# A change to a kernel

A Trainium2 kernel in Tile for eight cores. Each change is traced through the code before it is run; then its result is given, and at the end why.

## The inputs

From the reference program:

~~~python
kernel_name = 'mk_adaln_d1_jaxref_r4_538580'
~~~

The reference program's inputs, by name, type and shape, before any split over the cores:

~~~text
L0_attn_x: bfloat16 [16, 512, 256]
L0_attn_ln1_g: bfloat16 [256]
L0_attn_ln1_b: bfloat16 [256]
L0_attn_ln2_g: bfloat16 [256]
L0_attn_ln2_b: bfloat16 [256]
L0_attn_W_qkv: bfloat16 [256, 768]
L0_attn_W_O: bfloat16 [256, 256]
L0_attn_b_O: bfloat16 [256]
L0_attn_W_ug: bfloat16 [256, 384]
L0_attn_b_ug: bfloat16 [384]
L0_attn_B_w: bfloat16 [256, 128]
L0_attn_A: bfloat16 [128]
L0_attn_C_w: bfloat16 [128, 256]
L0_attn_mlp_W1: bfloat16 [256, 1024]
L0_attn_mlp_b1: bfloat16 [1024]
L0_attn_mlp_W2: bfloat16 [1024, 256]
L0_attn_mlp_b2: bfloat16 [256]
L0_ffn_gate_w: bfloat16 [256, 8]
L0_ffn_dense_1_w: bfloat16 [8, 1024, 256]
L0_ffn_dense_1_b: bfloat16 [8, 1024]
L0_ffn_dense_2_w: bfloat16 [8, 256, 512]
L0_ffn_dense_2_b: bfloat16 [8, 256]
L0_c: bfloat16 [16, 256]
L0_wmod: bfloat16 [256, 1536]
~~~

## The kernel

This version passes the check below. Parts that the changes do not touch are left out, as marked.

~~~python
import contextlib
import concourse.bass as bass
from concourse import mybir
from concourse.libnrt import (
    PhysicalAddress, TRN2_NUM_CORES_PER_NODE, get_dma_mask_from_physical, logical_to_physical_core_id)
AX = ("core_a", "core_b", "hbm")
ACT = mybir.ActivationFunctionType
ALU = mybir.AluOpType
XX = mybir.AxisListType.X
BF = mybir.dt.bfloat16
F32 = mybir.dt.float32
I32 = mybir.dt.int32
U32 = mybir.dt.uint32
D = 256
NT = 8
CAP = 384
G1 = 128
G2 = CAP - G1
ROWS = 1024
PW = 130
NEG = -1.0e30
PIECES = ((0, 1), (1, 1), (2, 2), (4, 2), (6, 2))
NP = len(PIECES)
EPS = 1e-5
def input_shard_spec():
    return {"L0_attn_x": (AX, None, None), "L0_c": (AX, None)}
def kernel(tc, ins, outs):
    nc = tc.nc
    P = lambda n: ins["L0_attn_" + n]
    Q = lambda n: ins["L0_ffn_" + n]
    x, out = P("x"), outs[0]
    pid = nc.sync.partition_id()
    dsp = nc.dram_tensor("dispatch_rows", [8 * ROWS, PW], I32)
    yrt = nc.dram_tensor("returned_rows", [2 * 1024, D], BF)
# ... lines 35 to 40 left out
    ):
        def sc_tile(n=1024, dt=F32):
            return pssc.tile([128, n], dt, name="sc")
        def sm_tile(n=512, dt=F32):
            return pssm.tile([128, n], dt, name="sm")
        p1 = phs.enter_context(tc.sbuf_pool(name="ph1", bufs=1))
        wp = phs.enter_context(tc.sbuf_pool(name="work1", bufs=2))
        p0 = contextlib.ExitStack()
        pz = p0.enter_context(tc.sbuf_pool(name="ph0", bufs=1))
        xs = p1.tile([128, NT, D], BF, name="xs")
        rowc = cp.tile([4, 128], BF, name="rowc")
        rowa = cp.tile([4, 128], BF, name="rowa")
        mhalf = cp.tile([128, 8], F32, name="mhalf")
        nc.gpsimd.memset(mhalf[:], -0.5)
        ident = cp.tile([128, 128], BF, name="ident")
        nc.vector.memset(ident[:], 0.0)
        nc.gpsimd.affine_select(out=ident[:], in_=ident[:], compare_op=ALU.not_equal, fill=1.0, base=0,
                                pattern=[[-1, 128]], channel_multiplier=1)
        warm = cp.tile([128, 8], F32, name="warm")
        nc.scalar.activation(out=warm[:], in_=mhalf[:], func=ACT.Tanh)
        rowb = cp.tile([14, 128], BF, name="rowb")
        def load_row(eng, dst, r, ap, n):
            eng.dma_start(out=dst[r:r + n, :], in_=ap)
        load_row(nc.sync, rowc, 0, ins["L0_c"].rearrange("b (k p) -> (b k) p", p=128), 4)
        nc.sync.dma_start(out=xs[:, 0:4, :], in_=x[0].rearrange("(t p) d -> p t d", p=128))
        wmod = pz.tile([128, 2, 1536], BF, name="wmod")
        wmv = ins["L0_wmod"].rearrange("(k p) n -> p k n", p=128)
        nc.scalar.dma_start(out=wmod[:, :, 0:512], in_=wmv[:, :, 0:512])
        wqkv = p1.tile([128, 2, 768], BF, name="wqkv")
        nc.scalar.dma_start(out=wqkv[:], in_=P("W_qkv").rearrange("(k p) n -> p k n", p=128))
        load_row(nc.sync, rowa, 0, P("ln1_g").rearrange("(k p) -> k p", p=128), 2)
        load_row(nc.sync, rowa, 2, P("ln1_b").rearrange("(k p) -> k p", p=128), 2)
        nc.sync.dma_start(out=xs[:, 4:8, :], in_=x[1].rearrange("(t p) d -> p t d", p=128))
        rowloads = [(0, P("ln2_g"), 2), (2, P("ln2_b"), 2), (4, P("b_ug")[0:128], 1), (5, P("A"), 1), (6, P("mlp_b1"), 8)]
        for r, ap, n in rowloads:
            load_row(nc.sync, rowb, r, ap.rearrange("(k p) -> k p", p=128), n)
        i_c, i_g1, i_b1 = 0, 4, 6
        i_g2, i_b2, i_bu, i_A, i_m1 = 8, 10, 12, 13, 14
        bw = p1.tile([128, 2, 128], BF, name="bw")
        nc.sync.dma_start(out=bw[:], in_=P("B_w").rearrange("(k p) n -> p k n", p=128))
        wug = p1.tile([128, 2, 384], BF, name="wug")
        nc.sync.dma_start(out=wug[:], in_=P("W_ug").rearrange("(k p) n -> p k n", p=128))
        nc.sync.dma_start(out=wmod[:, :, 512:1536], in_=wmv[:, :, 512:1536])
        w1m = p1.tile([128, 2, 1024], BF, name="w1m")
        nc.sync.dma_start(out=w1m[:], in_=P("mlp_W1").rearrange("(k p) n -> p k n", p=128))
        w2m = p1.tile([128, 8, D], BF, name="w2m")
        nc.sync.dma_start(out=w2m[:], in_=P("mlp_W2").rearrange("(k p) n -> p k n", p=128))
        wo = p1.tile([128, 2, D], BF, name="wo")
        nc.sync.dma_start(out=wo[:], in_=P("W_O").rearrange("(k p) n -> p k n", p=128))
        cw = p1.tile([128, D], BF, name="cw")
        nc.sync.dma_start(out=cw[:], in_=P("C_w")[:, :])
        rb = p1.tile([128, 3, D], BF, name="rb")
        nc.vector.memset(rb[:], 0.0)
        nc.sync.dma_start(out=rb[0:1, 1, :], in_=P("b_ug")[128:384].rearrange("(a n) -> a n", a=1))
        nc.sync.dma_start(out=rb[0:1, 0, :], in_=P("b_O").rearrange("(a n) -> a n", a=1))
        nc.sync.dma_start(out=rb[0:1, 2, :], in_=P("mlp_b2").rearrange("(a n) -> a n", a=1))
        gw = cp.tile([128, 2, 8], BF, name="gw")
        nc.sync.dma_start(out=gw[:], in_=Q("gate_w").rearrange("(k p) n -> p k n", p=128))
        b2r = cp.tile([128, D], BF, name="b2r")
        nc.vector.memset(b2r[:], 0.0)
        nc.sync.dma_start(out=b2r[0:8, :], in_=Q("dense_2_b")[:, :])
        b1r = cp.tile([128, 1024], BF, name="b1r")
        nc.vector.memset(b1r[:], 0.0)
        nc.sync.dma_start(out=b1r[0:8, :], in_=Q("dense_1_b")[:, :])
        b1n = p1.tile([32, 256], BF, name="b1n")
        nc.sync.dma_start(out=b1n[:], in_=Q("dense_1_b").rearrange("e (c n) -> (e c) n", c=4))
        w1t = [bp.tile([128, 2, 2, 512], BF, name=f"w1t{e}") for e in range(8)]
        w2t = [bp.tile([128, 4, D], BF, name=f"w2t{e}") for e in range(8)]
        for e in range(8):
            v1 = Q("dense_1_w")[e].rearrange("(f two) d -> two f d", two=2)
            for gv in range(2):
                nc.sync.dma_start_transpose(out=w1t[e][:, :, gv, :], in_=v1[gv])
            nc.sync.dma_start_transpose(out=w2t[e][:], in_=Q("dense_2_w")[e])
        xnT = p1.tile([128, 2, 64 + 1024], BF, name="xnT")
        nc.vector.memset(xnT[:, :, 0:64], 0.0)
        wq = p1.tile([128, 2, 2, 4, 4, 32], BF, name="wq")
        nc.gpsimd.memset(wq[:].rearrange("p a b c d e -> p (a b c d e)"), 0.0)
        kone_b = cp.tile([2, 4, 32], BF, name="kone_b")
        nc.vector.memset(kone_b[:], 0.0)
        nc.vector.memset(kone_b[:, :, 16:17], 1.0)
        mq = p1.tile([128, 4, 128], BF, name="mq")
        nc.vector.memset(mq[:], 0.0)
        mk = p1.tile([128, 8, 64], BF, name="mk")
        nc.vector.memset(mk[:], 0.0)
        kT = p1.tile([128, 4, 64 + 1024], BF, name="kT")
        nc.vector.memset(kT[:, :, 0:64], 0.0)
        mts = [p1.tile([128, 4, 4, 32], BF, name=f"mt{i}") for i in range(2)]
        for m in mts:
            nc.vector.memset(m[:].rearrange("p a b c -> p (a b c)"), 0.0)
        va = p1.tile([128, 2, 8, 16, 17], BF, name="va")
        nc.vector.memset(va[:, :, :, :, 16:17], 1.0)
        ones = cp.tile([128, 128], BF, name="ones")
        nc.vector.memset(ones[:], 1.0)
        vec = cp.tile([128, 22], F32, name="vec")
        tps = sm_tile(1024, BF)
        nc.tensor.transpose(tps[:, 0:4], rowc[:], ident[0:4, 0:4])
        ch = cp.tile([128, 4], F32, name="ch")
        nc.scalar.mul(ch[:], tps[:, 0:4], 0.5)
        tpk = sm_tile(1024, BF)
        nc.tensor.transpose(tpk[:, 0:2], kone_b[:].rearrange("p a b -> p (a b)"), ident[0:2, 0:2])
        kone = cp.tile([128, 1], F32, name="kone")
        nc.scalar.copy(kone[:], tpk[:, 0:1])
        th_ = cp.tile([128, 4], F32, name="th_")
        nc.scalar.activation(out=th_[:], in_=ch[:], func=ACT.Tanh)
        scb = pz.tile([128, 2, 4, 128], BF, name="scb")
        for i in range(4):
            nc.scalar.activation(out=scb[:, 0, i, :], in_=th_[:, i:i + 1].broadcast_to([128, 128]), func=ACT.Identity,
                                 scale=ch[:, i:i + 1], bias=ch[:, i:i + 1])
        mod0 = pz.tile([128, 2, 2 * D], F32, name="mod0")
        mod = p1.tile([128, 2, 3 * D], F32, name="mod")
        def modulate(b, n):
            pm = sm_tile()
            i = 0
            for hl in range(2 if n else 1):
                for k in range(2):
                    nc.tensor.matmul(pm[:], scb[:, hl, 2 * b + k, :], wmod[:, k, n * 512:(n + 1) * 512], start=(i == 0), stop=(i == (3 if n else 1)))
                    i += 1
            return pm
        def clamp_gate(dst, src):
            ab = wp.tile([128, D], F32, name="fa", bufs=4)
            nc.scalar.copy(dst, src)
            nc.scalar.activation(out=ab[:], in_=dst, func=ACT.Abs)
            nc.gpsimd.tensor_scalar(out=dst, in0=dst, scalar1=0.0, scalar2=2.0, op0=ALU.is_ge, op1=ALU.mult)
            nc.gpsimd.tensor_scalar(out=dst, in0=dst, scalar1=-1.0, scalar2=None, op0=ALU.add)
            nc.gpsimd.tensor_scalar(out=ab[:], in0=ab[:], scalar1=0.25, scalar2=None, op0=ALU.max)
            nc.gpsimd.tensor_tensor(out=dst, in0=dst, in1=ab[:], op=ALU.mult)
# ... lines 167 to 176 left out
        def ln_stats(src, n):
            st = wp.tile([128, n, 6], F32, name="st")
            mv = wp.tile([128, n, 2], F32, name="mv", bufs=4)
            rstd = wp.tile([128, n], F32, name="rstd", bufs=4)
            for i in range(n):
                nc.vector.bn_stats(out=st[:, i, :], in_=src(i))
                nc.vector.bn_aggr(out=mv[:, i, :], in_=st[:, i, :])
            nc.vector.tensor_scalar(out=rstd[:], in0=mv[:, :, 1], scalar1=EPS, scalar2=None, op0=ALU.add)
            with tc.high_priority():
                pows.append(nc.gpsimd.tensor_tensor(out=rstd[:], in0=rstd[:], in1=mhalf[:, 0:n], op=ALU.pow))
            return mv[:, :, 0], rstd
        def ada(out_, src, mean, rstd, scale, shift):
            t_ = wp.tile([128, D], F32, name="fa", bufs=4)
            nc.vector.scalar_tensor_tensor(out=t_[:], in0=src, scalar=mean, in1=scale, op0=ALU.subtract, op1=ALU.mult)
            nc.vector.scalar_tensor_tensor(out=out_, in0=t_[:], scalar=rstd, in1=shift, op0=ALU.mult, op1=ALU.add)
        hbf = p1.tile([128, NT, D], BF, name="hbf")
        qT = p1.tile([128, 4, 1024], BF, name="qT")
        stT = p1.tile([128, 1024], BF, name="stT")
        oT = p1.tile([128, 2, 1024], BF, name="oT")
        xo = bp.tile([128, NT, D], F32, name="xo")
        x1 = xo
        h2T = p1.tile([128, 2, 1024], BF, name="h2T")
        lg = cp.tile([128, NT, 8], F32, name="lg")
        mall = cp.tile([128, NT, 8], BF, name="mall")
        gbk = cp.tile([128, 2, D], F32, name="gbk")
        scatters = []
        ln1 = []
        def front_ln(b):
# ... lines 205 to 213 left out
            for i in range(4):
                mean, rstd = second_[i // 2]
                xh1 = wp.tile([128, D], BF, name="xb", bufs=3)
# ... lines 217 to 249 left out
        abc = p1.tile([128, 512], F32, name="abc")
        dr = p1.tile([128, 512], F32, name="dr")
        with tc.issue_after(pows[3].ins):
            nc.gpsimd.tensor_copy(abc[:], vec[:, i_A:i_A + 1].broadcast_to([128, 512]))
        def front_qk(b, gs):
            c0 = 512 * b
            rhs = lambda k: xnT[:, k, 64 + c0:64 + c0 + 512]
            for g in gs:
                pq = sc_tile()
                for qk in range(2):
                    for k in range(2):
                        nc.tensor.matmul(pq[:, 512 * qk:512 * qk + 512], wq[:, qk, k, g].rearrange("p a b -> p (a b)"), rhs(k), start=(k == 0), stop=(k == 1))
                nc.scalar.mul(qT[:, g, c0:c0 + 512], pq[:, 0:512], 0.25)
                nc.scalar.activation(out=kT[:, g, 64 + c0:64 + c0 + 512], in_=pq[:, 512:1024], func=ACT.Identity, bias=kone[:], scale=1.0)
        def front_v(b, pars=(0, 1)):
            c0 = 512 * b
            for par in pars:
                pvv = sc_tile()
                for s in range(4):
                    a = c0 + 128 * s + 64 * par
                    for k in range(2):
                        nc.tensor.matmul(pvv[:, 256 * s:256 * s + 256], xnT[:, k, a:a + 128], wqkv[:, k, 512:768], start=(k == 0), stop=(k == 1))
                nc.scalar.copy(
                    va[:, par, 4 * b:4 * b + 4, :, 0:16], pvv[:].rearrange("p (s h d) -> p s h d", s=4, h=16))
        def front_ssm(b):
            c0 = 512 * b
            rhs = lambda k: xnT[:, k, 64 + c0:64 + c0 + 512]
            pd = sm_tile()
            for k in range(2):
                nc.tensor.matmul(pd[:], bw[:, k, :], rhs(k), start=(k == 0), stop=False)
            for k in range(2):
                nc.tensor.matmul(pd[:], wug[:, k, 0:128], rhs(k), start=False, stop=(k == 1))
            nc.scalar.activation(out=dr[:], in_=pd[:], func=ACT.Identity, bias=vec[:, i_bu:i_bu + 1], scale=1.0)
            nc.vector.tensor_tensor_scan(out=stT[:, c0:c0 + 512], data0=abc[:], data1=dr[:], initial=0.0, op0=ALU.mult, op1=ALU.add)
        osbs = [p1.tile([128, 4, 16, 16], BF, name=f"osb{b}") for b in range(2)]
# ... lines 285 to 303 left out
        def attn_sub(b, g):
            c0 = 512 * b
            mt = mts[g % 2]
            pt = sm_tile(1024, BF)
            for w in range(4):
                nc.tensor.transpose(pt[:, w * 128:(w + 1) * 128], mt[:, w].rearrange("p a b -> p (a b)"), ident[:])
            nc.vector.tensor_tensor(out=qT[:, g, c0:c0 + 512], in0=qT[:, g, c0:c0 + 512], in1=pt[:, 0:512], op=ALU.add)
        exs, pos, last_exp = {}, {}, []
        def attn_exp(b, g, jp):
# ... lines 313 to 325 left out
            ex = exs[jp] = wp.tile([128, 1024], BF, name="ex", bufs=3)
            last_exp.append(nc.scalar.activation(out=ex[:], in_=ps[:], func=ACT.Exp))
        def attn_pv(b, g, jp):
# ... lines 329 to 340 left out
            if jp == 1:
                rc = wp.tile([128, 4, 4, 1], F32, name="rc")
# ... lines 343 to 345 left out
        wo2 = p1.tile([128, 2, 2, D], BF, name="wo2")
        cw2 = p1.tile([128, 2, D], BF, name="cw2")
        bo2 = p1.tile([128, 2, D], BF, name="bo2")
        def prep_mix():
            with tc.issue_after(pows[7].ins):
                prep_mix_()
        def prep_mix_():
            for i in range(2):
                nc.gpsimd.tensor_scalar(out=wo2[:, :, i, :], in0=wo[:], scalar1=0.5, scalar2=None, op0=ALU.mult)
            nc.gpsimd.tensor_scalar(out=cw2[:, 0, :], in0=cw[:], scalar1=-0.5, scalar2=None, op0=ALU.mult)
            nc.gpsimd.tensor_scalar(out=cw2[:, 1, :], in0=cw[:], scalar1=0.5, scalar2=None, op0=ALU.mult)
            for i in range(2):
                nc.gpsimd.tensor_scalar(out=bo2[:, i, :], in0=rb[:, 0, :], scalar1=0.5, scalar2=None, op0=ALU.mult)
            sc_ = cp.tile([128, 4], F32, name="sc_")
            nc.vector.scalar_tensor_tensor(out=sc_[:], in0=th_[:], scalar=1.0, in1=ch[:], op0=ALU.add, op1=ALU.mult)
            nc.vector.tensor_tensor(out=scb[:, 1], in0=sc_[:].unsqueeze(2).broadcast_to([128, 4, 128]), in1=scb[:, 0], op=ALU.subtract)
        def prep_mod(b, n):
            with tc.issue_after(pows[7].ins):
                pm = modulate(b, n)
                if n == 1:
                    nc.scalar.copy(sb[:, b, :], pm[:, 256:512])
                    clamp_gate(ga[:, b, :], pm[:, 0:256])
                else:
                    nc.scalar.activation(out=cb[:, b, :], in_=pm[:, 0:256], func=ACT.Copy, bias=1.0)
                    clamp_gate(gbk[:, b, :], pm[:, 256:512])
        def prep_route():
            with tc.issue_after(pows[7].ins):
                prep_route_()
        def prep_route_():
            pf = p1.tile([128, PW], I32, name="pf")
            nc.vector.memset(pf[:], 0)
            nc.vector.memset(pf[:, 128:129], 1 << 20)
            nc.sync.dma_start(out=dsp[:, :].rearrange("(p r) c -> p r c", p=128),
                              in_=pf[:].unsqueeze(1).broadcast_to([128, 64, PW]))
            nc.gpsimd.affine_select(out=tri[:], in_=ones[:, 0:128], compare_op=ALU.is_gt, fill=0.0, base=0,
                                    pattern=[[1, 128]], channel_multiplier=-1)
            nc.gpsimd.iota(iot8[:], pattern=[[1, 8]], base=0, channel_multiplier=0, allow_small_or_imprecise_dtypes=True)
            nc.gpsimd.iota(bas8[:], pattern=[[ROWS, 8]], base=0, channel_multiplier=0, allow_small_or_imprecise_dtypes=True)
            nc.gpsimd.iota(idv[:], pattern=[[128, NT], [1024, 2]], base=0, channel_multiplier=1)
            nc.gpsimd.affine_select(out=sel[:], in_=ones[:, :].unsqueeze(1).broadcast_to([128, 8, 128]), compare_op=ALU.is_equal, fill=0.0, base=0,
                                    pattern=[[-1, 8], [0, 128]], channel_multiplier=1)
            tpb = sm_tile(1024, BF)
            nc.tensor.transpose(tpb[:, 64:96], b1n[:].rearrange("a (f two) -> a two f", two=2)[:, 1, :], ident[0:32, 0:32])
            nc.vector.tensor_scalar(out=bvp[:].rearrange("p a b -> p (a b)"), in0=tpb[:, 64:96], scalar1=1.0, scalar2=None, op0=ALU.add)
            for b in range(2):
                nc.gpsimd.tensor_copy(xrs[b][:, :, :, 128:129], idv[:, 4 * b:4 * b + 4, :].unsqueeze(3))
        tri = cp.tile([128, 128], BF, name="tri")
        iot8 = cp.tile([128, 8], F32, name="iot8")
        bas8 = cp.tile([128, 8], F32, name="bas8")
        idv = cp.tile([128, NT, 2], I32, name="idv")
        bas = [bas8, cp.tile([128, 8], F32, name="bas1")]
        full = cp.tile([128, 1], I32, name="full")
        sel = cp.tile([128, 8, 128], BF, name="sel")
        bvp = cp.tile([128, 8, 4], F32, name="bvp")
        xrs = [p1.tile([128, 4, 2, PW], I32, name=f"xr{b}") for b in range(2)]
        def mix_o(b, ks=(0, 1)):
            c0 = 512 * b
            for k in ks:
                pt = sm_tile(1024, BF)
                for w in range(4):
                    nc.tensor.transpose(pt[:, w * 128:(w + 1) * 128], osbs[b][:, w, 8 * k:8 * k + 8, :].rearrange("p a b -> p (a b)"), ident[:])
                if b == 0 or k == 0:
                    nc.vector.tensor_copy(oT[:, k, c0:c0 + 512], pt[:, 0:512])
                else:
                    nc.scalar.copy(oT[:, k, c0:c0 + 512], pt[:, 0:512])
        def mix(b, tiles=range(4)):
            t0, c0 = 4 * b, 512 * b
            for i in tiles:
                tk = c0 + 128 * i
                ps = sc_tile()
                pg, pa = ps[:, 0:256], ps[:, 512:1024]
                for k in range(2):
                    nc.tensor.matmul(pg, xnT[:, k, 64 + tk:64 + tk + 128], wug[:, k, 128:384], start=(k == 0), stop=False)
                nc.tensor.matmul(pg, ones[:], rb[:, 1, :], start=False, stop=True)
                for k in range(2):
                    nc.tensor.matmul(pa, oT[:, k, tk:tk + 128], wo2[:, k].rearrange("p a b -> p (a b)"), start=(k == 0), stop=False, skip_group_check=True)
                nc.tensor.matmul(pa, stT[:, tk:tk + 128], cw2[:].rearrange("p a b -> p (a b)"), start=False, stop=False, skip_group_check=True)
                nc.tensor.matmul(ps[:, 768:1024], ident[:], hbf[:, t0 + i, :], start=False, stop=False, skip_group_check=True)
                nc.tensor.matmul(pa, ones[:], bo2[:].rearrange("p a b -> p (a b)"), start=False, stop=True, skip_group_check=True)
                th = wp.tile([128, D], F32, name="fa", bufs=4)
                nc.scalar.activation(out=th[:], in_=pg, func=ACT.Tanh, scale=0.5)
                nc.vector.tensor_tensor(out=th[:], in0=ps[:, 512:768], in1=th[:], op=ALU.mult)
                nc.vector.tensor_tensor(out=x1[:, t0 + i, :], in0=ps[:, 768:1024], in1=th[:], op=ALU.add)
        s1 = [t[:].rearrange("p (a d) -> p a d", a=2) for t in (abc, dr)]
        def mix_pre(b, tiles):
            t0, c0 = 4 * b, 512 * b
            for i in tiles:
                tk = c0 + 128 * i
                ps = sc_tile()
                pg, pa = ps[:, 0:256], ps[:, 512:1024]
                for k in range(2):
                    nc.tensor.matmul(pg, xnT[:, k, 64 + tk:64 + tk + 128], wug[:, k, 128:384], start=(k == 0), stop=False)
                nc.tensor.matmul(pg, ones[:], rb[:, 1, :], start=False, stop=True)
                nc.tensor.matmul(pa, stT[:, tk:tk + 128], cw2[:].rearrange("p a b -> p (a b)"), start=True, stop=False, skip_group_check=True)
                nc.tensor.matmul(ps[:, 768:1024], ident[:], hbf[:, t0 + i, :], start=False, stop=False, skip_group_check=True)
                nc.tensor.matmul(pa, ones[:], bo2[:].rearrange("p a b -> p (a b)"), start=False, stop=True, skip_group_check=True)
                nc.scalar.activation(out=s1[i // 2][:, i % 2, :], in_=pg, func=ACT.Tanh, scale=0.5)
                th = wp.tile([128, D], F32, name="fa", bufs=4)
                nc.vector.tensor_tensor(out=th[:], in0=ps[:, 512:768], in1=s1[i // 2][:, i % 2, :], op=ALU.mult)
                nc.vector.tensor_tensor(out=x1[:, t0 + i, :], in0=ps[:, 768:1024], in1=th[:], op=ALU.add)
                nc.gpsimd.tensor_scalar(out=s1[i // 2][:, i % 2, :], in0=s1[i // 2][:, i % 2, :], scalar1=1.0, scalar2=None, op0=ALU.add)
        def mix_fin(b):
            t0, c0 = 4 * b, 512 * b
            ps = sc_tile()
            for i in range(4):
                for k in range(2):
                    nc.tensor.matmul(ps[:, 256 * i:256 * i + 256], oT[:, k, c0 + 128 * i:c0 + 128 * i + 128], wo2[:, k, 0, :], start=(k == 0), stop=(k == 1), skip_group_check=True)
            for h in range(2):
                a = wp.tile([128, 2, D], F32, name="x2")
                nc.vector.tensor_tensor(out=a[:], in0=ps[:, 512 * h:512 * h + 512].rearrange("p (a d) -> p a d", a=2), in1=s1[h], op=ALU.mult)
                xv = x1[:, t0 + 2 * h:t0 + 2 * h + 2, :]
                nc.vector.tensor_tensor(out=xv, in0=a[:], in1=xv, op=ALU.add)
        def ln2(b):
# ... lines 459 to 461 left out
            nm2 = wp.tile([128, 4], F32, name="nm2")
            nc.vector.scalar_tensor_tensor(out=nm2[:], in0=mean, scalar=-1.0, in1=rstd[:], op0=ALU.mult, op1=ALU.mult)
            for i in range(4):
                xh2 = wp.tile([128, D], BF, name="xb", bufs=3)
# ... lines 466 to 478 left out
        hid = p1.tile([128, 8, 512], BF, name="hid")
        def mlp1(b, cs):
            c0 = 512 * b
            for c2 in cs:
                ph = sc_tile()
                for cc in range(2):
                    c = 2 * c2 + cc
                    for k in range(2):
                        nc.tensor.matmul(ph[:, 512 * cc:512 * cc + 512], w1m[:, k, c * 128:(c + 1) * 128], h2T[:, k, c0:c0 + 512], start=(k == 0), stop=(k == 1))
                for cc in range(2):
                    c = 2 * c2 + cc
                    nc.scalar.activation(out=hid[:, c, :], in_=ph[:, 512 * cc:512 * cc + 512], func=ACT.Gelu, bias=vec[:, i_m1 + c:i_m1 + c + 1], scale=1.0)
        def mlp2(b):
            t0 = 4 * b
            for i2 in range(2):
                pm = sm_tile()
                for ii in range(2):
                    i = 2 * i2 + ii
                    for c in range(8):
                        nc.tensor.matmul(pm[:, 256 * ii:256 * ii + 256], hid[:, c, i * 128:(i + 1) * 128], w2m[:, c, :], start=(c == 0), stop=False)
                    nc.tensor.matmul(pm[:, 256 * ii:256 * ii + 256], ones[:], rb[:, 2, :], start=False, stop=True)
                x2 = wp.tile([128, 2, D], F32, name="x2")
                nc.vector.tensor_tensor(out=x2[:], in0=pm[:].rearrange("p (a d) -> p a d", a=2), in1=ga[:, b, :].unsqueeze(1).broadcast_to([128, 2, D]), op=ALU.mult)
                nc.vector.tensor_tensor(out=xo[:, t0 + 2 * i2:t0 + 2 * i2 + 2, :], in0=x2[:], in1=x1[:, t0 + 2 * i2:t0 + 2 * i2 + 2, :], op=ALU.add)
        def route_h(b):
            t0, xr = 4 * b, xrs[b]
            n = 4 if b else 2
            for hf in range(4 // n):
                mean, rstd = ln_stats(lambda i: xo[:, t0 + n * hf + i, :], n)
                for i in range(n):
                    q = n * hf + i
                    ada(xr[:, q, 0, 0:128].bitcast(BF), xo[:, t0 + q, :], mean[:, i:i + 1], rstd[:, i:i + 1], cb[:, b, :], sb[:, b, :])
                    nc.scalar.copy(xr[:, q, 1, 0:128].bitcast(BF), xr[:, q, 0, 0:128].bitcast(BF))
        def route_a(b):
            t0, xr = 4 * b, xrs[b]
            pt = sm_tile(1024, BF)
            plg = sm_tile()
            h3T = wp.tile([128, 4, 2, 128], BF, name="h3T", bufs=1)
            for i in range(4):
                for k in range(2):
                    nc.tensor.transpose(pt[:, i * 256 + k * 128:i * 256 + (k + 1) * 128], xr[:, i, 0, k * 64:(k + 1) * 64].bitcast(BF), ident[:])
            h3f = h3T[:].rearrange("p i a b -> p (i a b)")
            nc.vector.tensor_copy(h3f[:, 0:512], pt[:, 0:512])
            nc.scalar.copy(h3f[:, 512:1024], pt[:, 512:1024])
            for i in range(4):
                for k in range(2):
                    nc.tensor.matmul(plg[:, i * 8:(i + 1) * 8], h3T[:, i, k, :], gw[:, k, :], start=(k == 0), stop=(k == 1), skip_group_check=True)
            nc.vector.tensor_copy(lg[:, t0:t0 + 4, :].rearrange("p a b -> p (a b)"), plg[:, 0:32])
        def route_b(b):
            t0, xr = 4 * b, xrs[b]
            mx = wp.tile([128, 4, 8], F32, name="mx")
            ix = wp.tile([128, 4, 8], U32, name="ix")
            for i in range(4):
                nc.vector.max_with_indices(mx[:, i, :], ix[:, i, :], lg[:, t0 + i, :])
            ixf = wp.tile([128, 4, 2, 1], F32, name="ixf")
            nc.vector.tensor_copy(ixf[:], ix[:, :, 0:2].unsqueeze(3))
            oh = wp.tile([128, 4, 2, 8], F32, name="oh")
            nc.vector.tensor_tensor(out=oh[:], in0=iot8[:].unsqueeze(1).unsqueeze(1).broadcast_to([128, 4, 2, 8]),
                                    in1=ixf[:].broadcast_to([128, 4, 2, 8]), op=ALU.is_equal)
            nc.vector.tensor_tensor(out=mall[:, t0:t0 + 4, :], in0=oh[:, :, 0, :], in1=oh[:, :, 1, :], op=ALU.add)
            wt = wp.tile([128, 4, 2], F32, name="wt")
            dl = wp.tile([128, 4], F32, name="dl")
            nc.vector.tensor_tensor(out=dl[:], in0=mx[:, :, 1], in1=mx[:, :, 0], op=ALU.subtract)
            if b == 0:
                nc.scalar.activation(out=dl[:], in_=dl[:], func=ACT.Tanh, scale=0.5)
                nc.vector.tensor_scalar(out=wt[:, :, 0], in0=dl[:], scalar1=-0.5, scalar2=0.5, op0=ALU.mult, op1=ALU.add)
                nc.vector.tensor_scalar(out=wt[:, :, 1], in0=dl[:], scalar1=0.5, scalar2=0.5, op0=ALU.mult, op1=ALU.add)
            else:
                nc.scalar.activation(out=wt[:, :, 0], in_=dl[:], func=ACT.Sigmoid, scale=-1.0)
                nc.scalar.activation(out=wt[:, :, 1], in_=dl[:], func=ACT.Sigmoid)
            nc.vector.tensor_copy(xr[:, :, :, 129:130].bitcast(F32), wt[:].unsqueeze(3))
            prk = sm_tile()
            for i in range(4):
                t = t0 + i
                for tt in range(t0, t):
                    nc.tensor.matmul(prk[:, i * 8:(i + 1) * 8], ones[:, 0:128], mall[:, tt, :], start=(tt == t0), stop=False, skip_group_check=True)
                nc.tensor.matmul(prk[:, i * 8:(i + 1) * 8], tri[:], mall[:, t, :], start=(t == t0), stop=True, skip_group_check=True)
            for tt in range(t0, t0 + 4):
                nc.tensor.matmul(prk[:, 32:40], ones[:, 0:128], mall[:, tt, :], start=(tt == t0), stop=(tt == t0 + 3), skip_group_check=True)
            rk = wp.tile([128, 4, 8], F32, name="rk")
            nc.vector.tensor_tensor(out=rk[:], in0=prk[:, 0:32].rearrange("p (a b) -> p a b", a=4),
                                    in1=bas[b][:].unsqueeze(1).broadcast_to([128, 4, 8]), op=ALU.add)
            if b == 0:
                nc.vector.scalar_tensor_tensor(out=bas[1][:], in0=prk[:, 32:40], scalar=float(G1), in1=bas8[:], op0=ALU.max, op1=ALU.add)
            else:
                fl = wp.tile([128, 8], F32, name="fl")
                nc.vector.tensor_tensor(out=fl[:], in0=bas[1][:], in1=bas8[:], op=ALU.subtract)
                nc.vector.tensor_tensor(out=fl[:], in0=prk[:, 32:40], in1=fl[:], op=ALU.add)
                fm = wp.tile([128, 1], F32, name="fm")
                nc.vector.tensor_reduce(out=fm[:], in_=fl[:], axis=XX, op=ALU.max)
                nc.vector.tensor_copy(full[:], fm[:])
            nc.vector.tensor_tensor(out=oh[:], in0=oh[:], in1=rk[:].unsqueeze(2).broadcast_to([128, 4, 2, 8]), op=ALU.mult)
            pf32 = wp.tile([128, 4, 2], F32, name="pf32")
            nc.vector.tensor_reduce(out=pf32[:], in_=oh[:], axis=XX, op=ALU.add)
            pos = wp.tile([128, 4, 2], U32, name="pos")
            nc.vector.tensor_copy(pos[:], pf32[:])
            poss[b] = pos
        poss = {}
        def scatter(b, tiles):
            xr, pos = xrs[b], poss[b]
            for i in tiles:
                for kk in range(2):
                    with tc.high_priority():
                      s = nc.gpsimd.indirect_dma_start(
                        out=dsp[:, :], out_offset=bass.IndirectOffsetOnAxis(ap=pos[:, i, kk:kk + 1], axis=0),
                        in_=xr[:, i, kk, :], in_offset=None)
                    for o in scatters:
                        tc.declare_no_dep(s.ins, o.ins, reason="each token and choice has its own row")
                    scatters.append(s)
        returns = []
        def give_back(ys, rows_):
            r = nc.gpsimd.indirect_dma_start(
                out=yrt[:, :], out_offset=bass.IndirectOffsetOnAxis(ap=rows_[:, 128:129].bitcast(U32), axis=0),
                in_=ys, in_offset=None, bounds_check=2047, oob_is_err=False)
            for o in returns:
                tc.declare_no_dep(r.ins, o.ins, reason="each token and choice has its own row")
            returns.append(r)
        b1v = b1r[:].rearrange("a (f two) -> a two f", two=2)
        xe1s, xeT1s, act1s = {}, {}, {}
        def gather1(e):
            xe = xe1s[e] = pg.tile([128, PW], I32, name="xe1", bufs=8)
            nc.sync.dma_start(out=xe[:], in_=dsp[e * ROWS:e * ROWS + G1, :])
        def turn1(e, eng=nc.vector.tensor_copy, pt=None):
            xeT = xeT1s[e] = pg.tile([128, 2, G1], BF, name="xeT1", bufs=3)
            pt = pt or sm_tile(1024, BF)
            for k in range(2):
                nc.tensor.transpose(pt[:, k * 128:(k + 1) * 128], xe1s[e][:, k * 64:(k + 1) * 64].bitcast(BF), ident[:])
            eng(xeT[:].rearrange("p a b -> p (a b)"), pt[:, 0:256])
        def first1(e):
            xeT = xeT1s[e]
            ps = sc_tile()
            for gv in range(2):
                for c in range(4):
                    o_ = ps[:, 512 * gv + 128 * c:512 * gv + 128 * c + 128]
                    for k in range(2):
                        nc.tensor.matmul(o_, w1t[e][:, k, gv, c * 128:(c + 1) * 128], xeT[:, k, :], start=(k == 0), stop=False, skip_group_check=True)
                    nc.tensor.matmul(o_, b1v[:, gv, c * 128:(c + 1) * 128], sel[:, e, :], start=False, stop=True, skip_group_check=True)
            sg = pg.tile([128, 512], BF, name="sg1", bufs=2)
            nc.scalar.activation(out=sg[:], in_=ps[:, 0:512], func=ACT.Sigmoid, scale=1.702)
            vv = pg.tile([128, 512], BF, name="vv1", bufs=2)
            nc.scalar.activation(out=vv[:], in_=ps[:, 512:1024], func=ACT.Copy, bias=1.0)
            gs = pg.tile([128, 512], BF, name="gs1", bufs=2)
            nc.vector.scalar_tensor_tensor(out=gs[:], in0=ps[:, 0:512], scalar=9.0, in1=sg[:], op0=ALU.min, op1=ALU.mult)
            nc.vector.tensor_scalar(out=vv[:], in0=vv[:], scalar1=10.0, scalar2=-8.0, op0=ALU.min, op1=ALU.max)
            ac = act1s[e] = pg.tile([128, 512], BF, name="ac1", bufs=3)
            nc.vector.tensor_tensor(out=ac[:], in0=vv[:], in1=gs[:], op=ALU.mult)
        def second1(e):
            py = sm_tile()
            for c in range(4):
                nc.tensor.matmul(py[:, 0:256], act1s[e][:, c * 128:(c + 1) * 128], w2t[e][:, c, :], start=(c == 0), stop=False)
            nc.tensor.matmul(py[:, 0:256], sel[:, e, 0:128], b2r[:], start=False, stop=True)
            ys = pg.tile([128, D], BF, name="ys1", bufs=3)
            nc.scalar.activation(out=ys[:], in_=py[:, 0:256], func=ACT.Copy, scale=xe1s[e][:, 129:130].bitcast(F32))
            give_back(ys[:], xe1s[e])
        steps = [(b, g) for b in range(2) for g in range(4)]
        def hp(f, *args):
            with tc.high_priority():
                f(*args)
        mid = {
            0: lambda: (front_qk(0, (2,)),),
            1: lambda: (front_ln(1), prep_mix(), front_qk(0, (3,)), front_ssm(0)),
            2: lambda: (front_qk(1, (1,)), prep_mod(0, 1)),
            3: lambda: (front_qk(1, (3,)), front_v(1, (0,))),
            4: lambda: (mix_o(0), mix(0, (0, 1))),
# ... lines 643 to 646 left out
        after = {
            1: lambda: (front_qk(1, (0,)),),
            2: lambda: (front_qk(1, (2,)), prep_mod(0, 2)),
            3: lambda: (front_v(1, (1,)), front_ssm(1), prep_route(), prep_mod(1, 2)),
            4: lambda: (mix(0, (2, 3)),),
            5: lambda: (mix_pre(1, (0,)), hp(ln2, 0)),
# ... lines 653 to 655 left out
        with tc.manual_schedule(engines={mybir.EngineType.PE}):
# ... lines 657 to 684 left out
            p0.close()
            pg = phs.enter_context(tc.sbuf_pool(name="first", bufs=1, reuse_waits="tile"))
            with tc.issue_after(last_exp[-1].ins):
                nc.scalar.activation(out=warm[:], in_=mhalf[:], func=ACT.Gelu)
# ... lines 689 to 710 left out
            turn1(5)
            for e in range(4, 8):
                first1(e)
                if e + 2 < 8:
                    turn1(e + 2)
                second1(e - 2)
            second1(6)
            second1(7)
        phs.close()
        p2 = phs.enter_context(tc.sbuf_pool(name="ph2", bufs=1, reuse_waits="tile"))
        wp = phs.enter_context(tc.sbuf_pool(name="work2", bufs=3, reuse_waits="tile"))
        xes, xeTs, acts = {}, {}, {}
        def gather(e):
            xe = xes[e] = p2.tile([128, 2, PW], I32, name=f"xe{e}")
            nc.sync.dma_start(out=xe[:], in_=dsp[e * ROWS + G1:e * ROWS + CAP, :].rearrange("(s p) c -> p s c", p=128))
        def turn(e):
            xeT = xeTs[e] = wp.tile([128, 2, G2], BF, name="xeT")
            pt = sm_tile(1024, BF)
            for k in range(2):
                for s in range(2):
                    nc.tensor.transpose(pt[:, G2 * k + s * 128:G2 * k + (s + 1) * 128], xes[e][:, s, k * 64:(k + 1) * 64].bitcast(BF), ident[:])
            nc.vector.tensor_copy(xeT[:], pt[:, 0:2 * G2].rearrange("p (k n) -> p k n", k=2))
            acts[e] = wp.tile([128, 4, G2], BF, name="act")
        def first(e, h):
            xeT, act = xeTs[e], acts[e]
            ps = sc_tile()
            pg_, pv_ = ps[:, 0:512], ps[:, 512:1024]
            for cc in range(2):
                c = 2 * h + cc
                o_ = pg_[:, G2 * cc:G2 * cc + G2]
                for k in range(2):
                    nc.tensor.matmul(o_, w1t[e][:, k, 0, c * 128:(c + 1) * 128], xeT[:, k, :], start=(k == 0), stop=False, skip_group_check=True)
                nc.tensor.matmul(o_, b1v[:, 0, c * 128:(c + 1) * 128], sel[:, e, :].unsqueeze(1).broadcast_to([128, 2, 128]), start=False, stop=True, skip_group_check=True)
            for cc in range(2):
                c = 2 * h + cc
                o_ = pv_[:, G2 * cc:G2 * cc + G2]
                for k in range(2):
                    nc.tensor.matmul(o_, w1t[e][:, k, 1, c * 128:(c + 1) * 128], xeT[:, k, :], start=(k == 0), stop=(k == 1), skip_group_check=True)
            sg = wp.tile([128, 512], BF, name="sg")
            nc.scalar.activation(out=sg[:], in_=pg_, func=ACT.Sigmoid, scale=1.702)
            vv = wp.tile([128, 512], BF, name="vv")
            for cc in range(2):
                nc.scalar.activation(out=vv[:, G2 * cc:G2 * cc + G2], in_=pv_[:, G2 * cc:G2 * cc + G2], func=ACT.Identity, bias=bvp[:, e, 2 * h + cc:2 * h + cc + 1], scale=1.0)
            gs = wp.tile([128, 512], BF, name="gs")
            nc.vector.scalar_tensor_tensor(out=gs[:], in0=pg_, scalar=9.0, in1=sg[:], op0=ALU.min, op1=ALU.mult)
            nc.vector.tensor_scalar(out=vv[:], in0=vv[:], scalar1=10.0, scalar2=-8.0, op0=ALU.min, op1=ALU.max)
            nc.vector.tensor_tensor(out=act[:, 2 * h:2 * h + 2, :].rearrange("p a b -> p (a b)"), in0=gs[:], in1=vv[:], op=ALU.mult)
        def second(e, s):
            xe, act = xes[e], acts[e]
            py = sm_tile()
            for c in range(4):
                nc.tensor.matmul(py[:, 0:256], act[:, c, s * 128:(s + 1) * 128], w2t[e][:, c, :], start=(c == 0), stop=False)
            nc.tensor.matmul(py[:, 0:256], sel[:, e, 0:128], b2r[:], start=False, stop=True)
            ys = wp.tile([128, D], BF, name="ys", bufs=8)
            wt_ = xe[:, s, 129:130].bitcast(F32)
            if s == 0:
                nc.scalar.activation(out=ys[:], in_=py[:, 0:256], func=ACT.Copy, scale=wt_)
            else:
                nc.vector.tensor_scalar(out=ys[:], in0=py[:, 0:256], scalar1=wt_, scalar2=None, op0=ALU.mult)
            give_back(ys[:], xe[:, s, :])
        for e in range(8):
            gather(e)
        with tc.manual_schedule(engines={mybir.EngineType.PE}):
            turn(0)
            turn(1)
            first(0, 0)
            first(0, 1)
            for e in range(8):
                nxt = e + 1 < 8
                if nxt:
                    first(e + 1, 0)
                if e + 2 < 8:
                    turn(e + 2)
                if nxt:
                    first(e + 1, 1)
                second(e, 0)
                second(e, 1)
                if e == 5:
                    fullest = nc.values_load(full[0:1, 0:1], min_val=0, max_val=ROWS)
        def rest(e, r):
            xe = wp.tile([128, PW], I32, name="xe", bufs=4)
            nc.sync.dma_start(out=xe[:], in_=dsp[e * ROWS + r:e * ROWS + r + 128, :])
            pt = sm_tile(1024, BF)
            for k in range(2):
                nc.tensor.transpose(pt[:, k * 128:(k + 1) * 128], xe[:, k * 64:(k + 1) * 64].bitcast(BF), ident[:])
            xeT = wp.tile([128, 2, 128], BF, name="xeT")
            nc.scalar.copy(xeT[:].rearrange("p a b -> p (a b)"), pt[:, 0:256])
            ps = sc_tile()
            for gv in range(2):
                for c in range(4):
                    o_ = ps[:, 512 * gv + 128 * c:512 * gv + 128 * c + 128]
                    for k in range(2):
                        nc.tensor.matmul(o_, w1t[e][:, k, gv, c * 128:(c + 1) * 128], xeT[:, k, :], start=(k == 0), stop=False, skip_group_check=True)
                    nc.tensor.matmul(o_, b1v[:, gv, c * 128:(c + 1) * 128], sel[:, e, :], start=False, stop=True, skip_group_check=True)
            sg = wp.tile([128, 512], BF, name="sg")
            nc.scalar.activation(out=sg[:], in_=ps[:, 0:512], func=ACT.Sigmoid, scale=1.702)
            gs = wp.tile([128, 512], BF, name="gs")
            nc.vector.scalar_tensor_tensor(out=gs[:], in0=ps[:, 0:512], scalar=9.0, in1=sg[:], op0=ALU.min, op1=ALU.mult)
            vv = wp.tile([128, 512], BF, name="vv")
            nc.vector.tensor_scalar(out=vv[:], in0=ps[:, 512:1024], scalar1=9.0, scalar2=-9.0, op0=ALU.min, op1=ALU.max)
            act = wp.tile([128, 512], BF, name="act")
            nc.vector.scalar_tensor_tensor(out=act[:], in0=vv[:], scalar=1.0, in1=gs[:], op0=ALU.add, op1=ALU.mult)
            py = sm_tile()
            for c in range(4):
                nc.tensor.matmul(py[:, 0:256], act[:, c * 128:(c + 1) * 128], w2t[e][:, c, :], start=(c == 0), stop=False)
            nc.tensor.matmul(py[:, 0:256], sel[:, e, 0:128], b2r[:], start=False, stop=True)
            ys = wp.tile([128, D], BF, name="ys", bufs=8)
            nc.vector.tensor_scalar(out=ys[:], in0=py[:, 0:256], scalar1=xe[:, 128 + 1:130].bitcast(F32), scalar2=None, op0=ALU.mult)
            give_back(ys[:], xe)
        with tc.If(fullest > CAP):
            for e in range(8):
                for r in range(CAP, ROWS, 128):
                    rest(e, r)
        fins = [p2.tile([128, n, D], BF, name=f"fin{k}") for k, (t, n) in enumerate(PIECES)]
        evs = [p2.tile([128, 8, n, D], BF, name=f"every{k}") for k, (t, n) in enumerate(PIECES)]
        yv = yrt[:, :].rearrange("(k t p) d -> k p t d", k=2, p=128)
        y2s = []
        for k, (t, n) in enumerate(PIECES):
            y2s.append(p2.tile([128, 2, n, D], BF, name=f"y2{k}"))
            for kk, eng in enumerate((nc.sync, nc.scalar)):
                eng.dma_start(out=y2s[k][:, kk], in_=yv[kk][:, t:t + n, :])
        for k, (t, n) in enumerate(PIECES):
            y2 = y2s[k]
            a = p2.tile([128, n, D], F32, name=f"fa{k}")
            if k == 0:
                nc.vector.tensor_tensor(out=a[:], in0=y2[:, 0], in1=y2[:, 1], op=ALU.add)
                ysum = a[:]
            else:
                ps = sm_tile() if k < 3 else sc_tile(512)
                ysum = ps[:, 0:n * D].rearrange("p (n d) -> p n d", n=n)
                for kk in range(2):
                    nc.tensor.matmul(ps[:, 0:n * D], ident[:], y2[:, kk].rearrange("p n d -> p (n d)"), start=(kk == 0), stop=(kk == 1))
            nc.vector.tensor_tensor(out=a[:], in0=ysum, in1=gbk[:, t // 4, :].unsqueeze(1).broadcast_to([128, n, D]), op=ALU.mult)
            nc.vector.tensor_tensor(out=fins[k][:], in0=a[:], in1=xo[:, t:t + n, :], op=ALU.add)
        phys = lambda lg, arm: logical_to_physical_core_id(lg, arm.node_id_4, trn_type="TRN2")
        with tc.collective(replica_groups=[list(range(8))], shared_outs=[e[:] for e in evs], sems=NP) as cc:
            for k in range(NP):
                for arm in tc.SwitchCoreId([mybir.EngineType.Pool], n=4 * TRN2_NUM_CORES_PER_NODE):
                    rank = arm.logical % 8
                    first = arm.logical - rank
                    dst = phys(first, arm)
                    pa = PhysicalAddress.from_phys(dst)
                    cc.remote_dma(evs[k][:, rank], fins[k][:], remote_sem=cc.sems[k], pid=pa.pnc, routing_id=pa.rid,
                                  dma_engine_mask=get_dma_mask_from_physical(arm.pa.phys, dst))
# ... lines 855 to 857 left out
        with tc.If(pid == 0):
            for k in range(NP):
                t0, n = PIECES[k]
                for t in range(t0, t0 + n):
                    nc.sync.dma_start(out=out.rearrange("(r b) (t p) d -> t b p r d", p=128, r=8)[t % 4, t // 4],
                                      in_=evs[k][:, :, t - t0, :])
~~~

## The check

Each version is built for the chip and then run in the instruction-level simulator with its race detector on. The run must end, and the outputs must be finite and agree with the reference within bounds. A version can fail by a data race, a semaphore race, a deadlock, NaN or inf, wrong values, a read of memory that it has not written, or a refusal by the build. The simulator fills memory that was never written with NaN and refuses most reads of bytes that still belong to an earlier tile. Tile gives a tile its slot at its first write; tiles of one tag take their slots in the order in which the code first writes them, while other ready work may be reordered; a deadlock over slots is found when the kernel is built.

## Change 1, to the kernel above

~~~diff
--- before.py
+++ after.py
@@ -98,7 +98,8 @@
         nc.sync.dma_start(out=gw[:], in_=Q("gate_w").rearrange("(k p) n -> p k n", p=128))
         b2r = cp.tile([128, D], BF, name="b2r")
         nc.vector.memset(b2r[:], 0.0)
-        nc.sync.dma_start(out=b2r[0:8, :], in_=Q("dense_2_b")[:, :])
+        for i in range(4):
+            nc.sync.dma_start(out=b2r[32 * i:32 * i + 8, :], in_=Q("dense_2_b")[:, :])
         b1r = cp.tile([128, 1024], BF, name="b1r")
         nc.vector.memset(b1r[:], 0.0)
         nc.sync.dma_start(out=b1r[0:8, :], in_=Q("dense_1_b")[:, :])
@@ -396,6 +397,8 @@
         bas = [bas8, cp.tile([128, 8], F32, name="bas1")]
         full = cp.tile([128, 1], I32, name="full")
         sel = cp.tile([128, 8, 128], BF, name="sel")
+        wex = cp.tile([128, 2, 4, 32], BF, name="wex")
+        nc.gpsimd.memset(wex[:].rearrange("p a b c -> p (a b c)"), 0.0)
         bvp = cp.tile([128, 8, 4], F32, name="bvp")
         xrs = [p1.tile([128, 4, 2, PW], I32, name=f"xr{b}") for b in range(2)]
         def mix_o(b, ks=(0, 1)):
@@ -547,6 +550,9 @@
                 nc.scalar.activation(out=wt[:, :, 0], in_=dl[:], func=ACT.Sigmoid, scale=-1.0)
                 nc.scalar.activation(out=wt[:, :, 1], in_=dl[:], func=ACT.Sigmoid)
             nc.vector.tensor_copy(xr[:, :, :, 129:130].bitcast(F32), wt[:].unsqueeze(3))
+            ow = wp.tile([128, 4, 2, 8], BF, name="ow", bufs=1)
+            nc.gpsimd.tensor_tensor(out=ow[:], in0=oh[:], in1=wt[:].unsqueeze(3).broadcast_to([128, 4, 2, 8]), op=ALU.mult)
+            nc.gpsimd.tensor_tensor(out=wex[:, b, :, 0:8], in0=ow[:, :, 0, :], in1=ow[:, :, 1, :], op=ALU.add)
             prk = sm_tile()
             for i in range(4):
                 t = t0 + i
@@ -625,9 +631,8 @@
         def second1(e):
             py = sm_tile()
             for c in range(4):
-                nc.tensor.matmul(py[:, 0:256], act1s[e][:, c * 128:(c + 1) * 128], w2t[e][:, c, :], start=(c == 0), stop=False)
-            nc.tensor.matmul(py[:, 0:256], sel[:, e, 0:128], b2r[:], start=False, stop=True)
-            ys = pg.tile([128, D], BF, name="ys1", bufs=3)
+                nc.tensor.matmul(py[:, 0:256], act1s[e][:, c * 128:(c + 1) * 128], w2t[e][:, c, :], start=(c == 0), stop=(c == 3))
+            ys = pg.tile([128, D], BF, name="ys1", bufs=2)
             nc.scalar.activation(out=ys[:], in_=py[:, 0:256], func=ACT.Copy, scale=xe1s[e][:, 129:130].bitcast(F32))
             give_back(ys[:], xe1s[e])
         steps = [(b, g) for b in range(2) for g in range(4)]
@@ -720,6 +725,7 @@
         p2 = phs.enter_context(tc.sbuf_pool(name="ph2", bufs=1, reuse_waits="tile"))
         wp = phs.enter_context(tc.sbuf_pool(name="work2", bufs=3, reuse_waits="tile"))
         xes, xeTs, acts = {}, {}, {}
+        wexT = p2.tile([128, 2, 128], BF, name="wexT")
         def gather(e):
             xe = xes[e] = p2.tile([128, 2, PW], I32, name=f"xe{e}")
             nc.sync.dma_start(out=xe[:], in_=dsp[e * ROWS + G1:e * ROWS + CAP, :].rearrange("(s p) c -> p s c", p=128))
@@ -759,8 +765,7 @@
             xe, act = xes[e], acts[e]
             py = sm_tile()
             for c in range(4):
-                nc.tensor.matmul(py[:, 0:256], act[:, c, s * 128:(s + 1) * 128], w2t[e][:, c, :], start=(c == 0), stop=False)
-            nc.tensor.matmul(py[:, 0:256], sel[:, e, 0:128], b2r[:], start=False, stop=True)
+                nc.tensor.matmul(py[:, 0:256], act[:, c, s * 128:(s + 1) * 128], w2t[e][:, c, :], start=(c == 0), stop=(c == 3))
             ys = wp.tile([128, D], BF, name="ys", bufs=8)
             wt_ = xe[:, s, 129:130].bitcast(F32)
             if s == 0:
@@ -785,6 +790,17 @@
                     first(e + 1, 1)
                 second(e, 0)
                 second(e, 1)
+                if e == 3:
+                    pw_ = sm_tile(1024, BF)
+                    for b in range(2):
+                        nc.tensor.transpose(pw_[:, 128 * b:128 * b + 128], wex[:, b].rearrange("p a b -> p (a b)"), ident[:])
+                    nc.vector.tensor_copy(wexT[:].rearrange("p a b -> p (a b)"), pw_[:, 0:256])
+                if e == 4:
+                    pb_ = sm_tile()
+                    nc.tensor.matmul(pb_[:, 0:256], wexT[0:32, 0, :], b2r[0:32, :], start=True, stop=True, tile_position=(0, 0))
+                    a0 = p2.tile([128, D], F32, name="a0")
+                    nc.vector.tensor_tensor(out=a0[:], in0=pb_[:, 0:256], in1=gbk[:, 0, :], op=ALU.mult)
+                    nc.vector.tensor_tensor(out=xo[:, 0, :], in0=xo[:, 0, :], in1=a0[:], op=ALU.add)
                 if e == 5:
                     fullest = nc.values_load(full[0:1, 0:1], min_val=0, max_val=ROWS)
         def rest(e, r):
@@ -812,8 +828,7 @@
             nc.vector.scalar_tensor_tensor(out=act[:], in0=vv[:], scalar=1.0, in1=gs[:], op0=ALU.add, op1=ALU.mult)
             py = sm_tile()
             for c in range(4):
-                nc.tensor.matmul(py[:, 0:256], act[:, c * 128:(c + 1) * 128], w2t[e][:, c, :], start=(c == 0), stop=False)
-            nc.tensor.matmul(py[:, 0:256], sel[:, e, 0:128], b2r[:], start=False, stop=True)
+                nc.tensor.matmul(py[:, 0:256], act[:, c * 128:(c + 1) * 128], w2t[e][:, c, :], start=(c == 0), stop=(c == 3))
             ys = wp.tile([128, D], BF, name="ys", bufs=8)
             nc.vector.tensor_scalar(out=ys[:], in0=py[:, 0:256], scalar1=xe[:, 128 + 1:130].bitcast(F32), scalar2=None, op0=ALU.mult)
             give_back(ys[:], xe)
@@ -838,8 +853,11 @@
             else:
                 ps = sm_tile() if k < 3 else sc_tile(512)
                 ysum = ps[:, 0:n * D].rearrange("p (n d) -> p n d", n=n)
+                for i in range(n):
+                    r = 32 * ((t + i) % 4)
+                    nc.tensor.matmul(ps[:, i * D:(i + 1) * D], wexT[r:r + 32, t // 4, :], b2r[r:r + 32, :], start=(i == 0), stop=False, skip_group_check=True, tile_position=(r, 0))
                 for kk in range(2):
-                    nc.tensor.matmul(ps[:, 0:n * D], ident[:], y2[:, kk].rearrange("p n d -> p (n d)"), start=(kk == 0), stop=(kk == 1))
+                    nc.tensor.matmul(ps[:, 0:n * D], ident[:], y2[:, kk].rearrange("p n d -> p (n d)"), start=False, stop=(kk == 1), skip_group_check=True)
             nc.vector.tensor_tensor(out=a[:], in0=ysum, in1=gbk[:, t // 4, :].unsqueeze(1).broadcast_to([128, n, D]), op=ALU.mult)
             nc.vector.tensor_tensor(out=fins[k][:], in0=a[:], in1=xo[:, t:t + n, :], op=ALU.add)
         phys = lambda lg, arm: logical_to_physical_core_id(lg, arm.node_id_4, trn_type="TRN2")
~~~

### Trace

1. The hunks in the diff's order.
   - `b2r`: four DMAs fill rows 32i..32i+7, i = 0..3, instead of one filling rows 0..7.
   - `wex`: new `cp` tile [128, 2, 4, 32] bf16, zeroed on GpSimd.
   - `route_b`: new tag `ow` (bufs=1), with two GpSimd ops writing `wex[:, b, :, 0:8]`.
   - `second1`: bias matmul removed, `stop=(c == 3)`, tag `ys1` goes from 3 to 2 buffers.
   - `wexT`: new `p2` tile [128, 2, 128] bf16.
   - `second`: bias matmul removed, stop moved.
   - Expert loop: at e == 3, two transposes and a copy to `wexT`. At e == 4, a K=32 matmul, then a product added into `xo[:, 0, :]`.
   - `rest`: bias matmul removed, stop moved.
   - Final pieces: n matmuls with K=32 at `tile_position=(r, 0)` precede the two identity matmuls in the same `ps`.

2. `b2r`. Is every row read later also written? `nc.vector.memset(b2r[:], 0.0)` covers 128 rows, then the DMAs fill 0..7, 32..39, 64..71 and 96..103. Rows 8..31 of each group stay zero. Tile orders each DMA after the memset because the bytes overlap. The highest row written is 103, so all are in bounds.

3. `wex` in `route_b`. Does GpSimd read `oh` while it is still one-hot? The new ops are traced after `wt` is filled and before `nc.vector.tensor_tensor(out=oh[:], in0=oh[:], in1=rk...`. Tile records that rewrite as a write after read, so VectorE waits for GpSimd. The operands are SBUF tiles, as GpSimd requires. Shapes: `oh` is [128, 4, 2, 8], `wt` broadcasts to the same, and `ow` matches. The sum of two [128, 4, 8] views goes to `wex[:, b, :, 0:8]`. The second GpSimd op reads the first through SBUF. Each lane stays on its own partition, and Tile supplies the semaphores as well. `ow` is first written for b = 0 and then for b = 1; its only reader is the add just behind it, so one buffer cannot form a cycle. `route_b` is partly left out in the listing's statement, but these lines are printed.

4. `ys1` with two buffers. Can `second1` hang? Each `ys` is written by ScalarE and read by one indirect DMA in `give_back`. The third write waits for the first DMA, which needs only `ys` and `xe1s[e]`. That DMA does not wait for a later `ys`, so no cycle appears.

5. Removed bias matmuls. Each chain still starts with `start=(c == 0)` and now closes at c = 3. Nothing else depended on the removed instruction; `sel` is still used by `first1`, `first` and `rest`.

6. Transposes at e == 3. For b = 0 the output is columns 0..127 of a bf16 tile, for b = 1 columns 128..255. Row 32i + j of `wexT[:, b, :]` holds `wex[p, b, i, j]`, which is the weight of expert j for token p of tile 4b + i. Both halves of `wex` are complete from the memset and `route_b`. `wexT` is fully written by `tensor_copy` of 256 columns before any read.

7. The matmul at e == 4. `wexT[0:32, 0, :]` against `b2r[0:32, :]` gives the bias of tile 0, [128, 256], in a PSUM tile of its own. `a0` is this times `gbk[:, 0, :]`, added into `xo[:, 0, :]`. Piece 0 (t = 0, n = 1) later computes (y0 + y1)·gbk + xo, so the bias enters once. It is the only row-tiled matmul near that point; neighbours use the full array and other PSUM tiles. This part is consistent.

8. Values in the remaining pieces. k = 1: t = 1, r = 32, `wexT[32:64, 0, :]`. k = 2: t = 2, r = 64 and 96, batch 0. k = 3: t = 4, r = 0 and 32, batch 1. k = 4: t = 6, r = 64 and 96, batch 1. Rows and batches agree with step 6. SBUF start partitions 0/32/64/96 agree with the row tile positions.

9. Do the flags keep both halves? For k = 2, i = 0 starts the group and clears the bits of the whole bank. i = 1 runs without start onto columns 256..511, where the bits are clear, so it overwrites. The identity matmuls then add over 512 columns. The arithmetic is right if the writes occur one after another.

10. Do they occur one after another? For k = 2 the instructions are `ps[:, 0:256]` from row tile 64 and `ps[:, 256:512]` from row tile 96. `ps` is 512 fp32, 2 KiB, one bank, and M = 128 touches all four quadrants. The Trainium skill's page on TensorE says that matmuls in distinct row groups run concurrently, starting about 4 ns apart, and each here streams 256 columns, over 100 ns even warm. Their program order therefore does not keep the writes apart.

11. Does something else order the pair? Both read `wexT` and `b2r`, long complete, and both use the slot of `ps` already taken by i = 0. No other engine acts between them, so no semaphore wait falls there. Under Tile, two TensorE instructions on one bank get queue order only, which does not cover different row tiles. The Trainium skill's PSUM page says that different row tiles cannot access the same bank at the same time and that software must synchronise them; it measured a collision for such writes into one bank and quadrant at four or more columns. Disjoint columns do not help, since the bank is the unit.

12. Other trips. k = 1 has a single row tile, so no pair. k = 3 repeats the conflict with row tiles 0 and 32, and k = 4 with 64 and 96; `sc_tile(512)` is again one bank. The identity matmuls use all rows, so they share row groups with the tiles before them.

13. Weighing. Routing of weights, bias rows, accumulation flags and slots all close. What remains is the unsynchronised pair of row-tiled writes into one PSUM bank, at k = 2 and repeated at k = 3 and 4 on every schedule, since the code's dependences on `ps` give the two writes of a pair queue order only. The forecast is a PSUM bank conflict reported as a data race. The remaining doubt is whether the detector models concurrency between row tiles.

Verdict before the run: it fails with a data race (chance of passing: 22 in 100).

### Result

The version failed with a data race.

~~~text
concourse.bass_interp.WorkerRaceCondition: Worker process crashed during simulation: 1 (exit code 1), 2 (exit code 1), 3 (exit code 1), 4 (exit code 1), 5 (exit code 1), 6 (exit code 1), 7 (exit code 1), 8 (exit code 1)
Worker 1 raised bass_rust.PsumBankConflict: PSUM bank conflict (core 0): PE WRITE(sm_5311) and the earlier PE WRITE(sm_5311) both use PSUM bank 6, partitions 0-31, and nothing orders them: the earlier instruction is PE instruction #3476 and engine PE is only synchronized with PE instructions through #3472. PSUM collision: two Tensor Engine matmuls from different row tiles (stationary operands at SBUF partitions 64 and 96, tiling mode 32x128) write the same PSUM bank quadrant (partitions 0-127 and 0-127) without ordering. The PE array runs different row tiles of one tiling mode concurrently; on [cut]
Prior Instruction I-5312 :  PE Matmult wait:S[Activation_88]>=272 out=[dt.float32@sm_5311_set:[[512, 128], [1, 256]]] in=[dt.bfloat16@b2r_164_set+16384:[[256, 32], [1, 256]], dt.bfloat16@wexT_2686_set+16384:[[256, 32], [1, 128]]] start_tensor_calc=True stop_tensor_calc=False tile_size=(32, 128) tile_position=(64, 0) ldweights=False  layer=timed_kernel
Current Instruction I-5313 :  PE Matmult out=[dt.float32@sm_5311_set+256:[[512, 128], [1, 256]]] in=[dt.bfloat16@b2r_164_set+24576:[[256, 32], [1, 256]], dt.bfloat16@wexT_2686_set+24576:[[256, 32], [1, 128]]] start_tensor_calc=False stop_tensor_calc=False tile_size=(32, 128) tile_position=(96, 0) ldweights=False  layer=timed_kernel
Prior Instruction Traceback:
File "kernel.py", line 858, in kernel
nc.tensor.matmul(ps[:, i * D:(i + 1) * D], wexT[r:r + 32, t // 4, :], b2r[r:r + 32, :], start=(i == 0), stop=False, skip_group_check=True, tile_position=(r, 0))
~~~

## Trying a fix

Steps 10 and 11 found this fault: in `sm_5311`, bank 6, I-5312 at `tile_position=(64, 0)` and I-5313 at `(96, 0)` are unordered. Each `i` needs its own bank, which cures step 12's pieces `k = 3` and `k = 4` as well.

~~~diff
--- before.py
+++ after.py
@@ -852,11 +852,12 @@
                 ysum = a[:]
             else:
-                ps = sm_tile() if k < 3 else sc_tile(512)
-                ysum = ps[:, 0:n * D].rearrange("p (n d) -> p n d", n=n)
+                ps = sm_tile() if n == 1 else sc_tile()
+                ysum = ps[:].rearrange("p (n d) -> p n d", n=n)[:, :, 0:D]
                 for i in range(n):
                     r = 32 * ((t + i) % 4)
-                    nc.tensor.matmul(ps[:, i * D:(i + 1) * D], wexT[r:r + 32, t // 4, :], b2r[r:r + 32, :], start=(i == 0), stop=False, skip_group_check=True, tile_position=(r, 0))
-                for kk in range(2):
-                    nc.tensor.matmul(ps[:, 0:n * D], ident[:], y2[:, kk].rearrange("p n d -> p (n d)"), start=False, stop=(kk == 1), skip_group_check=True)
+                    o_ = ps[:, 512 * i:512 * i + D]
+                    nc.tensor.matmul(o_, wexT[r:r + 32, t // 4, :], b2r[r:r + 32, :], start=True, stop=False, skip_group_check=True, tile_position=(r, 0))
+                    for kk in range(2):
+                        nc.tensor.matmul(o_, ident[:], y2[:, kk, i, :], start=False, stop=(kk == 1), skip_group_check=True)
             nc.vector.tensor_tensor(out=a[:], in0=ysum, in1=gbk[:, t // 4, :].unsqueeze(1).broadcast_to([128, n, D]), op=ALU.mult)
             nc.vector.tensor_tensor(out=fins[k][:], in0=a[:], in1=xo[:, t:t + n, :], op=ALU.add)
~~~

The two row tiles of a piece now write columns 0 and 512 of a two-bank tile, so they share no bank. Each bank has its own start and keeps its sum. `sc_tile()` already has 1024 columns elsewhere, so PSUM should not grow. A reused slot waits for VectorE's read of the earlier sum. The strided `ysum` skips the unwritten halves. What remains is a later fault that the crash hid, or the bf16 weights' rounding; both seem unlikely. Chance of passing: 86 in 100.

The patched version passed the check.

The run confirms that the pair is gone and the values agree; it was not run on a chip. The patch cures the fault by two banks. It also puts the identity matmuls of `i = 0` between the two row tiles, but by the rule the separate banks are enough. "Each `i` needs its own bank" is too strong: a wait between the two writes would also do. All row tiles and the short contraction stay; pieces 2 to 4 now take four 256-column identity matmuls instead of two of 512, and piece 2 moves to `sc_tile`.

## Why change 1 failed

The rule is in the Trainium skill's PSUM page: different row tiles of one tiling mode may not write the same bank and quadrant unordered. Before the change the final sums had only the two identity matmuls, which use the full array, so queue order was enough. A chip would be harmed: the skill page measured error 1004 at four or more fp32 columns per matmul, and these have 256.

The trace in hindsight. The forecast was right, by the true cause. Steps 10 and 11 decided it.

Step 12 recounts correctly, with k = 1 alone and k = 3 and 4 as further pairs, but the message reports only the pair at k = 2. The patched version passed with all three pieces split over two banks.

The result settles the doubt in step 13: the detector does model concurrent row tiles. The message names no instruction of the e == 3 and e == 4 work as a party to the conflict, and the patched version passed with that work unchanged. Step 3 is false in saying that `route_b` is partly left out: the listing prints it whole. Its conclusion does not depend on that.

To carry over. When a change splits matmuls into row tiles with `tile_position`, check whether two of one tiling mode with different row positions write the same PSUM bank and quadrant with nothing ordering them; disjoint columns and queue order do not suffice.
